# A change to a kernel

A Trainium2 kernel in raw Bass. Each change is traced through the code before it is run; then its result is given, and at the end why.

## The inputs

From the reference program:

~~~python
kernel_name = 'mk_flamingo_gated_d2_seqx_r8_cc55f9'
~~~

The reference program's inputs, by name, type and shape:

~~~text
x: float32 [16, 128, 128]
ctx_1024: float32 [16, 128, 128]
mask_BxS2_bf0: bool [16, 128]
g_xattn: float32 [2]
g_ffn: float32 [2]
L0_xattn_Wq: float32 [128, 128]
L0_xattn_bq: float32 [128]
L0_xattn_Wk: float32 [128, 128]
L0_xattn_bk: float32 [128]
L0_xattn_Wv: float32 [128, 128]
L0_xattn_bv: float32 [128]
L0_xattn_Wo: float32 [128, 128]
L0_xattn_bo: float32 [128]
L0_ffn_shared_up: float32 [1, 128, 512]
L0_ffn_shared_down: float32 [1, 512, 128]
L0_ffn_routed_up: float32 [8, 128, 512]
L0_ffn_routed_down: float32 [8, 512, 128]
L0_ffn_router_w: float32 [128, 8]
L1_xattn_Wq: float32 [128, 1024]
L1_xattn_Wk: float32 [128, 1024]
L1_xattn_Wv: float32 [128, 1024]
L1_xattn_Wo: float32 [1024, 128]
L1_xattn_bo: float32 [128]
L1_ffn_gate_w: float32 [8, 128]
L1_ffn_gate_b: float32 [8]
L1_ffn_w1: float32 [8, 512, 128]
L1_ffn_b1: float32 [8, 512]
L1_ffn_w2: float32 [8, 128, 512]
L1_ffn_b2: float32 [8, 128]
~~~

## The kernel

This version passes the check below. Parts that the changes do not touch are left out, as marked.

~~~python
from contextlib import ExitStack
import numpy as np
import concourse.bass as bass
from concourse import mybir
F32 = mybir.dt.float32
U8 = mybir.dt.uint8
I32 = mybir.dt.int32
ALU = mybir.AluOpType
ACT = mybir.ActivationFunctionType
AX = mybir.AxisListType.X
B, S, D = 16, 128, 128
HEADS = 16
DK = D // HEADS
DH = 64
INNER = HEADS * DH
F = 512
FC = F // 128
E = 8
G = 4
U = HEADS // G
PAIRS = B // 2
GROUPS = 4
GB = B // GROUPS
GT = GB * S
R = 8
ROW = D + 2
NTILES = [(uses * B * S + E * 127) // 128 for uses in (2, 1)]
EPS = 1e-5
FMAX = float(np.finfo(np.float32).max)
class Tools:
    def __init__(self, nc, ctx, tag, used):
        self.nc, self.ctx, self.tag, self.used = nc, ctx, tag, used
    def sb(self, name, shape, dt=F32):
        return self.ctx.enter_context(self.nc.sbuf_tensor(f"{self.tag}_{name}", shape, dt))
    def ps(self, name, shape, dt=F32):
        return self.ctx.enter_context(self.nc.psum_tensor(f"{self.tag}_{name}", shape, dt))
    def sem(self, name):
        self.used.append(self.nc.alloc_semaphore(f"{self.tag}_{name}"))
        return self.used[-1]
# ... lines 40 to 43 left out
def start_phase(nc, k, w):
    with ExitStack() as ctx:
        t = Tools(nc, ctx, "start", k.used)
        loaded = t.sem("loaded")
        x_loaded = t.sem("x_loaded")
        tanh_done = t.sem("tanh_done")
        block = ctx.enter_context(nc.Block())
        @block.sync
        def _(sp):
            sp.dma_start(k.x[:, :, :], w["xr"]).then_inc(x_loaded, 16)
            sp.dma_start(k.graw[:, 0:2], w["g_xattn"].partition_broadcast(128)).then_inc(loaded, 16)
            sp.dma_start(k.graw[:, 2:4], w["g_ffn"].partition_broadcast(128)).then_inc(loaded, 16)
            sp.dma_start(k.ident[:, :], w["ident"]).then_inc(loaded, 16)
            for layer, slots in enumerate(k.slots):
                sp.dma_start(slots.bitcast(I32), w[f"padding{layer}"]).then_inc(k.slots_set, 16)
# ... lines 59 to 64 left out
        def _(dve):
            nc.vector.memset(k.half[:, :], -0.5)
# ... lines 67 to 80 left out
    nc.vector.scalar_tensor_tensor(out=k.var[:, :], in0=k.diff[:, :], scalar=0.25, in1=k.var[:, :],
                                   op0=ALU.mult, op1=ALU.add).then_inc(ready, 1)
def attention_phase(nc, k, w, layer):
    first = layer == 0
    scale = float(np.float32(1.0) / np.sqrt(np.float32(DK if first else DH)))
    earlier = list(k.used)
    OC = 1 if first else HEADS * DH // 128
# ... lines 88 to 96 stand in the diff
            ones = t.sb("ones", [128, G, U, G, DK])
# ... lines 98 to 108 stand in the diff
        if first:
            qT = [t.sb(f"qT{i}", [128, U, S]) for i in range(2)]
            kraw = [t.sb(f"kraw{i}", [128, S]) for i in range(2)]
            kT = [t.sb(f"kT{i}", [128, G, S]) for i in range(2)]
            v = [t.sb(f"v{i}", [128, G, U, G, DK]) for i in range(2)]
        else:
            qT = [t.sb(f"qT{i}", [128, HEADS, S]) for i in range(2)]
            v = [t.sb(f"v{i}", [128, INNER]) for i in range(2)]
            bias = [t.sb(f"bias{i}", [128, S]) for i in range(2)]
        oT = [t.sb(f"oT{i}", [128, OC, S]) for i in range(2)]
        probs = [t.sb(f"probs{i}", [128, G, S]) for i in range(2 * U)]
        top = [t.sb(f"top{i}", [128, G]) for i in range(2 * U)]
        total = [t.sb(f"total{i}", [128, G]) for i in range(2 * U)]
        inv = [t.sb(f"inv{i}", [128, G]) for i in range(2 * U)]
        pT = [t.sb(f"pT{i}", [128, G, S]) for i in range(2)]
        sc_ps = [t.ps(f"sc_ps{i}", [128, G, S]) for i in range(2)]
        t_ps = [t.ps(f"t_ps{i}", [128, G, S]) for i in range(2)]
        q_ps = t.ps("q_ps", [128, G, S])
# ... lines 127 to 133 stand in the diff
        rstd_ready = t.sem("rstd_ready")
        base_own = t.sem("base_own")
        base_ready = t.sem("base_ready")
        xn_ready, xnT_made, xnT_ready = t.sem("xn_ready"), t.sem("xnT_made"), t.sem("xnT_ready")
        q_made, q_ready = t.sem("q_made"), t.sem("q_ready")
        v_made, v_ready = t.sem("v_made"), t.sem("v_ready")
        sc_made, top_ready, shifted = t.sem("sc_made"), t.sem("top_ready"), t.sem("shifted")
        exp_done, pT_made, pT_ready = t.sem("exp_done"), t.sem("pT_made"), t.sem("pT_ready")
        o_made, o_ready = t.sem("o_made"), t.sem("o_ready")
        y_made, x_ready, stats_ready = t.sem("y_made"), t.sem("x_ready"), t.sem("stats_ready")
        if first:
            zeros_set, ones_set = t.sem("zeros_set"), t.sem("ones_set")
            k_made, kraw_ready, k_ready = t.sem("k_made"), t.sem("kraw_ready"), t.sem("k_ready")
# ... lines 147 to 158 stand in the diff
            return 2 * i + par + ahead, (par + ahead) % 2
        def turns(i, par, ahead):
# ... lines 161 to 175 stand in the diff
                sp.dma_start(ctxT[par][:, :], w["ctxT"][par]).then_inc(ctx_in[par], 16)
            for dst, src in experts:
                sp.dma_start(dst, src).then_inc(k.w_in[layer], 16)
            for dst, src in biases:
                sp.dma_start(dst, src).then_inc(k.bias_in, 16)
            with sp.Fori(1, PAIRS) as i:
                for par in range(2):
                    b, _p = batch(i, par)
                    if first:
                        sp.wait_ge(v_made, b - 1)
# ... lines 186 to 192 stand in the diff
                b, q = batch(i, par, ahead)
                pe.wait_ge(xn_ready, b + 1)
                if not (isinstance(b, int) and b == 0):
                    pe.wait_ge(q_ready, QE * b)
                nc.tensor.transpose(q_ps[:, 0, :], xn[q][:, :], k.ident[:, :]).then_inc(xnT_made, 1)
            def project_q(i, par, ahead, g):
                b, q = batch(i, par, ahead)
                pe.wait_ge(xnT_ready, b + 1)
                if first:
                    nc.tensor.matmul(q_ps[:, 0, :], wq[:, :], xnT[q][:, :], start=True, stop=True).then_inc(q_made, 1)
                    return
                if g or not (isinstance(b, int) and b == 0):
                    pe.wait_ge(q_ready, QE * b + g)
                for hh in range(G):
                    mm = nc.tensor.matmul(q_ps[:, hh, :], wqk[:, G * g + hh, :], xnT[q][:, :], start=True, stop=True)
                mm.then_inc(q_made, 1)
            def project_k(i, par, ahead):
                b, q = batch(i, par, ahead)
                pe.wait_ge(ctx_in[q], 16 * (turns(i, par, ahead) + 1))
                if not (isinstance(b, int) and b == 0):
                    pe.wait_ge(v_ready, b)
                nc.tensor.matmul(kv_ps[:, 0, :], wk[:, :], ctxT[q][:, :], start=True, stop=True).then_inc(k_made, 1)
            def project_v(i, par, ahead, half):
                b, q = batch(i, par, ahead)
                if first:
                    pe.wait_ge(kraw_ready, b + 1)
                    nc.tensor.matmul(kv_ps[:, 0, :], ctxT[q][:, :], wv[:, :], start=True, stop=True).then_inc(v_made, 1)
                    return
                pe.wait_ge(ctx_in[q], 16 * (turns(i, par, ahead) + 1))
                if half or not (isinstance(b, int) and b == 0):
                    pe.wait_ge(v_ready, VE * b + half)
                nc.tensor.matmul(kv_ps[:, :, :].rearrange("p a b -> p (a b)"), ctxT[q][:, :],
                                 wv[:, half * 512:half * 512 + 512], start=True, stop=True).then_inc(v_made, 1)
            def scores(i, par, ahead, g):
                b, q = batch(i, par, ahead)
                if first:
                    pe.wait_ge(q_ready, b + 1)
                    pe.wait_ge(k_ready, b + 1)
                else:
                    pe.wait_ge(q_ready, QE * b + g + 1)
                    pe.wait_ge(ctx_in[q], 16 * (turns(i, par, ahead) + 1))
                if g >= 2 or not (isinstance(b, int) and b == 0):
                    pe.wait_ge(shifted if first else masked, U * b + g - 1)
                if first:
                    nc.tensor.matmul(sc_ps[g % 2][:, :, :].rearrange("p a b -> p (a b)"), qT[q][:, g, :],
                                     kT[q][:, :, :].rearrange("p a b -> p (a b)"), start=True, stop=True).then_inc(sc_made, 1)
                    return
                for hh in range(G):
                    mm = nc.tensor.matmul(sc_ps[g % 2][:, hh, :], qT[q][:, G * g + hh, :], ctxT[q][:, :],
                                          start=True, stop=True)
                mm.then_inc(sc_made, 1)
            def turn_probs(i, par, g):
# ... lines 245 to 248 left out
                for hh in range(G):
                    mm = nc.tensor.transpose(t_ps[g % 2][:, hh, :], probs[U * q + g][:, hh, :], k.ident[:, :])
                mm.then_inc(pT_made, 1)
            def values(i, par, ahead, g):
                b, q = batch(i, par, ahead)
                pe.wait_ge(pT_ready, U * b + g + 1)
                pe.wait_ge(v_ready, VE * b + VE)
                if first:
                    if g == 0 and not (isinstance(b, int) and b == 0):
                        pe.wait_ge(o_ready, b)
                    elif g == 0:
                        pe.wait_ge(ones_set, G)
                    for hh in range(G):
                        mm = nc.tensor.matmul(o_ps[32 * g:32 * g + 32, 0, :],
                                              v[q][:, hh, g, :, :].rearrange("p a b -> p (a b)"),
                                              pT[g % 2][:, hh, :], start=(hh == 0), stop=(hh == G - 1))
                    for hh in range(G):
                        mm = nc.tensor.matmul(o_ps[32 * g:32 * g + 32, 1, :],
                                              ones[:, hh, g, :, :].rearrange("p a b -> p (a b)"),
                                              pT[g % 2][:, hh, :], start=(hh == 0), stop=(hh == G - 1))
                else:
                    if g or not (isinstance(b, int) and b == 0):
                        pe.wait_ge(o_ready, U * b + g)
                    for hh in range(G):
                        h = G * g + hh
                        r = 64 * (hh % 2)
                        mm = nc.tensor.matmul(o_ps[r:r + 64, hh // 2, :], v[q][:, DH * h:DH * h + DH],
                                              pT[g % 2][:, hh, :], start=True, stop=True)
                mm.then_inc(o_made, 1)
            def project_out(i, par, ahead):
# ... lines 279 to 282 left out
                elif first:
                    pe.wait_ge(bo_full, 1)
                for c in range(OC):
                    mm = nc.tensor.matmul(y_ps[:, 0, :], oT[q][:, c, :], wo[:, c, :], start=(c == 0), stop=(c == OC - 1))
                mm.then_inc(y_made, 1)
            def pair(i, is_first, is_last):
                for par in range(2):
                    has_before = not (is_first and par == 0)
                    has_next = not (is_last and par == 1)
                    for g in range(U):
# ... lines 293 to 295 left out
                        elif has_before:
                            values(i, par, -1, U - 1)
                        if g == 0 and not is_last:
                            x_transpose(i, par, 2)
                        if g == 1 and has_before:
                            project_out(i, par, -1)
                        if g == 1 and has_next:
                            project_v(i, par, 1, 0)
                        if g == 2 and has_next and not first:
                            project_v(i, par, 1, 1)
                        if not is_last:
                            if first:
                                if g == 1:
                                    project_q(i, par, 2, 0)
                                if g == 2:
                                    project_k(i, par, 2)
                            else:
                                if g:
                                    project_q(i, par, 2, g - 1)
                                if g == 3:
                                    project_q(i, par, 2, 3)
                        if g < U - 1:
                            if has_next:
                                scores(i, par, 1, g + 1)
# ... lines 320 to 349 stand in the diff
                pair(i, False, False)
            pair(PAIRS - 1, False, True)
            values(PAIRS, 0, -1, U - 1)
# ... lines 353 to 371 stand in the diff
                    act.wait_ge(o_made, U * (b - 1))
                if first:
                    dst = v[q][:, :, :, :, :].rearrange("p h u c d -> p (h u c d)")
                    out = bass.AP(tensor=dst.tensor, offset=dst.offset,
                                  ap=[dst.ap[0], [D + DK, G], [G * DK, U], [1, DK]])
                    src = kv_ps[:, 0, :].rearrange("p (u h d) -> p h u d", u=U, h=G)
# ... lines 378 to 385 stand in the diff
                    if not (isinstance(i, int) and i == 0 and ahead == 0):
                        act.wait_ge(sc_made, U * (b - 1))
                    for u in range(U):
                        r = 32 * u
                        last = nc.scalar.activation(qT[q][r:r + 32, u, :], q_ps[r:r + 32, 0, :], ACT.Identity,
                                                    bias=bqkv[r:r + 32, 0:1])
                    last.then_inc(q_ready, 1)
# ... lines 393 to 399 stand in the diff
                p = probs[U * q + g][:, :, :]
                nc.scalar.activation(p, p, ACT.Exp, scale=scale).then_inc(exp_done, 1)
            def take_pT(i, par, g):
                b, q = batch(i, par)
                act.wait_ge(pT_made, U * b + g + 1)
                if g >= 2 or not (isinstance(b, int) and b == 0):
                    act.wait_ge(o_made, U * b + g - 1)
                nc.scalar.activation(pT[g % 2][:, :, :], t_ps[g % 2][:, :, :], ACT.Copy).then_inc(pT_ready, 1)
            def pair(i, is_first, is_last):
                for par in range(2):
                    has_next = not (is_last and par == 1)
                    for g in range(U):
                        take_pT(i, par, g)
                        if g == 0 and not is_last:
                            take_xnT(i, par, 2)
                        if g == 1 and has_next:
                            take_v(i, par, 1, 0)
                        if g == 2 and has_next and not first:
                            take_v(i, par, 1, 1)
                        if not is_last:
                            if first:
                                if g == 1:
                                    take_q(i, par, 2, 0)
                                if g == 2:
                                    take_k(i, par, 2)
                            else:
                                if g:
                                    take_q(i, par, 2, g - 1)
                                if g == 3:
# ... lines 429 to 452 stand in the diff
            pair(PAIRS - 1, False, True)
        @block.gpsimd
        def _(pool):
            if first:
                for q in range(2):
                    nc.gpsimd.memset(v[q][:, :, :, :, :], 0.0).then_inc(zeros_set, 1)
            pool.wait_ge(var_ready, 1)
            nc.gpsimd.tensor_tensor(k.rstd[:, :], k.var[:, :], k.half[:, :], ALU.pow).then_inc(rstd_ready, 1)
            pool.wait_ge(weights, 16 * NW)
            if first:
# ... lines 463 to 465 left out
                for hh in range(G):
                    nc.gpsimd.memset(ones[:, hh, :, hh, :], 1.0).then_inc(ones_set, 1)
            nc.gpsimd.tensor_scalar(bo[:, :], bo[:, :], k.tg[:, gate:gate + 1], None, ALU.mult).then_inc(base_own, 1)
            pool.wait_ge(base_own, 2 if first else 1)
            nc.gpsimd.tensor_tensor(k.base[:, :, :], k.x[:, :, :], rows(bo[:, :], B), ALU.add).then_inc(base_ready, 1)
            def mask_k(i, par, ahead):
# ... lines 472 to 475 left out
                nc.gpsimd.tensor_tensor(kT[q][:, :, :], rows(kraw[q][:, :], G), wide(headmask[:, :], S),
                                        ALU.mult).then_inc(k_ready, 1)
            def normalize(i, par, ahead, g):
# ... lines 479 to 481 left out
                nc.gpsimd.tensor_tensor(p, p, wide(inv[U * q + g][:, :], S), ALU.mult).then_inc(probs_ready, 1)
            def pair(i, is_last):
                for par in range(2):
                    has_next = not (is_last and par == 1)
                    for g in range(U):
                        if first:
                            pass
                        elif g == 0:
                            normalize(i, par, 0, U - 1)
                        elif has_next:
# ... lines 492 to 504 left out
        def _(dve):
            def norm(i, par, ahead):
                b, q = batch(i, par, ahead)
                if not (isinstance(i, int) and i == 0 and ahead == 0):
                    dve.wait_ge(xnT_made, b - 1)
# ... lines 510 to 513 left out
                nc.vector.tensor_scalar(xn[q][:, :], x, mean, rstd, ALU.subtract, ALU.mult).then_inc(xn_ready, 1)
            def make_bias(i, par, ahead):
# ... lines 516 to 518 left out
                nc.vector.scalar_tensor_tensor(out=bias[q][:, :], in0=hidden[:, b, :], scalar=-FMAX,
                                               in1=causal[:, :], op0=ALU.mult, op1=ALU.min).then_inc(bias_ready, 1)
            def find_top(i, par, ahead, g):
# ... lines 522 to 527 left out
                if first:
                    nc.vector.tensor_reduce(top[U * q + g][:, :], sc_ps[g % 2][:, :, :], AX, ALU.max).then_inc(top_ready, 1)
                else:
                    dve.wait_ge(bias_ready, b + 1)
                    nc.vector.tensor_tensor(p, sc_ps[g % 2][:, :, :], rows(bias[q][:, :], G), ALU.add).then_inc(masked, 1)
                    dve.wait_ge(masked, n + 1)
                    nc.vector.tensor_reduce(top[U * q + g][:, :], p, AX, ALU.max).then_inc(top_ready, 1)
            def shift(i, par, ahead, g):
# ... lines 536 to 538 left out
                src = sc_ps[g % 2][:, :, :] if first else p
                nc.vector.tensor_tensor(p, src, wide(top[U * q + g][:, :], S), ALU.subtract).then_inc(shifted, 1)
# ... lines 541 to 548 left out
            def take_o(i, par, ahead, g):
# ... lines 550 to 553 left out
                if first:
                    nc.vector.reciprocal(oinv[q][:, :], o_ps[:, 1, :]).then_inc(oinv_ready, 1)
                    dve.wait_ge(oinv_ready, b + 1)
                    nc.vector.tensor_tensor(oT[q][:, 0, :], o_ps[:, 0, :], oinv[q][:, :], ALU.mult).then_inc(o_ready, 1)
                else:
                    nc.vector.tensor_copy(oT[q][:, 2 * g:2 * g + 2, :], o_ps[:, 0:2, :]).then_inc(o_ready, 1)
            def finish(i, par, ahead):
                b, q = batch(i, par, ahead)
                dve.wait_ge(y_made, b + 1)
                nc.vector.scalar_tensor_tensor(out=k.x[:, b, :], in0=y_ps[:, 0, :], scalar=k.tg[:, gate:gate + 1],
# ... lines 564 to 568 left out
            def pair(i, is_first, is_last):
                for par in range(2):
                    has_before = not (is_first and par == 0)
                    has_next = not (is_last and par == 1)
                    for g in range(U):
# ... lines 574 to 579 left out
                        elif g == 0:
                            add_up(i, par, 0, U - 1)
                        elif has_next:
# ... lines 583 to 587 left out
                        elif g == 0:
                            invert(i, par, 0, U - 1)
                        elif has_next:
# ... lines 591 to 594 left out
                        else:
                            if g:
                                take_o(i, par, 0, g - 1)
                            elif has_before:
# ... lines 599 to 606 left out
            if first:
                for q in range(2):
                    last = nc.vector.memset(qT[q][:, :, :], 0.0)
                last.then_inc(zeros_set, 1)
                dve.wait_ge(weights, 16 * NW)
                nc.vector.tensor_scalar(bv[:, :], k.ident[:, :], 0.0, bqkv[:, 2:3], ALU.mult, ALU.add).then_inc(bv_ready, 1)
                dve.wait_ge(bv_made, 1)
                nc.vector.tensor_tensor(bo[:, :], y_ps[:, 0, :], bo[:, :], ALU.add).then_inc(bo_full, 1)
            dve.wait_ge(weights, 16 * NW)
# ... lines 616 to 637 left out
def experts_phase(nc, k, w, layer):
    first = layer == 0
    gate = 2 + layer
    PICKS = 2 if first else 1
    NT = NTILES[layer]
    tg = k.tg[:, gate:gate + 1]
    slots_dram, out_dram = k.slots[layer], k.outs[layer]
    with ExitStack() as ctx:
        t = Tools(nc, ctx, f"ffn{layer}", k.used)
# ... lines 647 to 650 left out
        before = t.sb("before", [128, 128])
        ones = t.sb("ones", [128, 128])
        ids = t.sb("ids", [128, PICKS, B], I32)
        rowbuf = [t.sb(f"rowbuf{p}", [128, B, ROW]) for p in range(PICKS)]
        xn = [t.sb(f"xn{i}", [128, D]) for i in range(2)]
        xrT = [t.sb(f"xrT{i}", [128, S]) for i in range(2)]
        if first:
# ... lines 658 to 663 stand in the diff
        pr, o1, o2, tmp = (t.sb(n, [128, B, E]) for n in ("pr", "o1", "o2", "tmp"))
        top, total, m1, i1, m2, i2 = (t.sb(n, [128, B]) for n in ("top", "total", "m1", "i1", "m2", "i2"))
        uses = t.sb("uses", [128, B, E])
        count = t.sb("count", [128, E, B])
        upto = [t.sb(f"upto{i}", [128, E, B]) for i in range(2)]
        tiles = t.sb("tiles", [128, E])
# ... lines 670 to 680 left out
        bank = [t.ps(f"bank{i}", [128, 512]) for i in range(8)]
        tr_ps = bank[6][:, 0:128]
        lg_ps = bank[7][:, 0:B * E].rearrange("p (b e) -> p b e", e=E)
        rank_ps = bank[5][:, 0:B * E]
        count_ps = bank[5][:, 128:128 + B * E]
        sup_ps, sdn_ps = bank[0:4], bank[4:6]
        up_ps, turn_ps, y_ps = bank[0:2], bank[2:4], bank[4:6]
        consts, shared_in = t.sem("consts"), t.sem("shared_in")
        norm_own, var_ready, rstd_ready = t.sem("norm_own"), t.sem("var_ready"), t.sem("rstd_ready")
        xn_ready, xnT_made, xr_ready = t.sem("xn_ready"), t.sem("xnT_made"), t.sem("xr_ready")
        rows_ready, lg_made, shifted, e_ready, own = (t.sem(n) for n in ("rows_ready", "lg_made", "shifted", "e_ready", "own"))
# ... lines 692 to 697 stand in the diff
        puts_begun = t.sem("puts_begun")
        tile_out = [t.sem(f"tile_out{i}") for i in range(R)]
        xt_made, xt_ready, up_made, h_ready, turned, hT_ready, y_made, y_ready = (
            t.sem(n) for n in ("xt_made", "xt_ready", "up_made", "h_ready", "turned", "hT_ready", "y_made", "y_ready"))
        z_in = [t.sem(f"z_in{g}") for g in range(GROUPS)]
        z1_added, z_added, stats_ready, stored = t.sem("z1_added"), t.sem("z_added"), t.sem("stats_ready"), t.sem("stored")
# ... lines 704 to 716 left out
        def _(sp):
            loads = [(router[:, :], w[f"router{layer}"]), (iota[:, :], w["iota"].partition_broadcast(128)),
                     (iota_tile[:, :], w["iota_tile"][0:NT].partition_broadcast(128)),
                     (edges[:, :], w["edges"].partition_broadcast(128)), (before[:, :], w["before"]),
                     (ones[:, :], w["ones"]), (ids[:, :, :], w["ids"][:, 0:PICKS, :])]
            if not first:
                loads += [(router_b[:, :], w["router_b1"].partition_broadcast(128))]
            for dst, src in loads:
                sp.dma_start(dst, src).then_inc(consts, 16)
# ... lines 726 to 731 stand in the diff
                    sp.wait_ge(tile_out[r], 16 * i)
                sp.dma_start(xin[r][:, :], slots_dram[tile]).then_inc(tile_in[r], 16)
            all_tiles(load, sp)
            for r in range(R):
                sp.wait_ge(tile_out[r], 16 * len(range(r, NT, R)))
            for g in range(GROUPS):
                for p in range(PICKS):
                    src = out_dram[p * B + GB * g:p * B + GB * g + GB].rearrange("b s d -> s b d")
                    sp.dma_start(z[:, p, GB * g:GB * g + GB, :], src).then_inc(z_in[g], 16)
            if not first:
                for g in range(GROUPS):
                    sp.wait_ge(z_added, g + 1)
                    sp.dma_start(w["out"][:, GB * g:GB * g + GB, :], k.x[:, GB * g:GB * g + GB, :]).then_inc(stored, 16)
                sp.wait_ge(stored, 16 * GROUPS)
        @block.tensor
        def _(pe):
            def turn_pair(i, is_first):
                for par in range(2):
                    b = 2 * i + par
                    pe.wait_ge(xn_ready, b + 1)
                    if not (is_first and par == 0):
                        pe.wait_ge(xr_ready, b)
                    nc.tensor.transpose(tr_ps, xn[par][:, :], k.ident[:, :]).then_inc(xnT_made, 1)
# ... lines 755 to 760 left out
            def shared_up(g):
                pe.wait_ge(xT_ready, GB * (g + 1))
                for c in range(FC):
                    if g:
                        pe.wait_ge(sh_ready, FC * (g - 1) + c + 1)
                    nc.tensor.matmul(sup_ps[c][:, :], sup[:, 128 * c:128 * c + 128],
                                     xT[:, GB * g:GB * g + GB, :].rearrange("p a b -> p (a b)"),
                                     start=True, stop=True).then_inc(sup_made, 1)
            def shared_down(g):
# ... lines 770 to 772 left out
                for s in range(GB):
                    for c in range(FC):
                        mm = nc.tensor.matmul(sdn_ps[g % 2][:, 128 * s:128 * s + 128], shT[g % 2][:, c, S * s:S * s + S],
                                              sdown[:, c, :], start=(c == 0), stop=(c == FC - 1))
                mm.then_inc(sdn_made, 1)
# ... lines 778 to 782 left out
            if first:
                pe.wait_ge(shared_in, 32)
                shared_up(0)
                shared_up(1)
                ranks()
                shared_down(0)
                pe.wait_ge(slots_ready, PICKS)
                for g in range(1, GROUPS):
# ... lines 791 to 796 stand in the diff
            pe.wait_ge(plan_ready, 1)
            pe.wait_ge(k.w_in[layer], 32)
            def turn_x(tile, i, r):
                pe.wait_ge(tile_in[r], 16 * (i + 1))
                if not (isinstance(tile, int) and tile == 0):
                    pe.wait_ge(xt_ready, tile)
                nc.tensor.transpose(tr_ps, xin[r][:, 0:D], k.ident[:, :]).then_inc(xt_made, 1)
# ... lines 804 to 812 left out
            def turn_h(tile, r):
# ... lines 814 to 816 left out
                for c in range(FC):
                    mm = nc.tensor.transpose(turn_ps[r % 2][:, 128 * c:128 * c + 128], h[r % 2][:, 128 * c:128 * c + 128], k.ident[:, :])
                mm.then_inc(turned, 1)
            def down(tile, r):
# ... lines 821 to 824 left out
                for c in range(FC):
                    mm = nc.tensor.matmul(y_ps[r % 2][:, 0:D], hT[r % 2][:, c, :], k.wdn[:, e, c, :], start=(c == 0), stop=(c == FC - 1))
                mm.then_inc(y_made, 1)
# ... lines 828 to 842 left out
        def _(act):
            def take(b, par, is_first):
                act.wait_ge(xnT_made, b + 1)
# ... lines 846 to 849 left out
                nc.scalar.activation(xrT[par][:, :], tr_ps, ACT.Copy).then_inc(xr_ready, 1)
# ... lines 851 to 855 left out
            act.wait_ge(shifted, 1)
            nc.scalar.activation(pr[:, :, :], pr[:, :, :], ACT.Exp).then_inc(e_ready, 1)
            if first:
                for g in range(GROUPS):
                    if g >= 2:
                        act.wait_ge(sdn_made, g - 1)
# ... lines 862 to 867 stand in the diff
                    act.wait_ge(up_made, tile - 1)
                nc.scalar.activation(xt[r % 2][:, :], tr_ps, ACT.Copy).then_inc(xt_ready, 1)
            def hidden(tile, r):
                act.wait_ge(turned, tile + 1)
                if not (isinstance(tile, int) and tile < 2):
                    act.wait_ge(y_made, tile - 1)
                nc.scalar.activation(hT[r % 2][:, :, :].rearrange("p c s -> p (c s)"), turn_ps[r % 2][:, :],
                                     ACT.Gelu if first else ACT.Relu).then_inc(hT_ready, 1)
            def step(tile, i, r, is_first):
                if left(tile) >= 3:
                    take_x(tile + 3, r + 3)
                if left(tile) >= 1:
                    hidden(tile + 1, r + 1)
            for r in range(3):
                take_x(r, r)
            hidden(0, 0)
            all_tiles(step, act)
        @block.gpsimd
        def _(pool):
            pool.wait_ge(var_ready, 1)
            nc.gpsimd.tensor_tensor(k.rstd[:, :], k.var[:, :], k.half[:, :], ALU.pow).then_inc(rstd_ready, 1)
# ... lines 889 to 914 left out
        def _(dve):
# ... lines 916 to 918 left out
            def norm(i, is_first):
                for par in range(2):
                    b = 2 * i + par
                    if not is_first:
                        dve.wait_ge(xnT_made, b - 1)
                    mean = k.mean[:, b:b + 1] if isinstance(b, int) else k.mean[:, bass.ds(b, 1)]
                    rstd = k.rstd[:, b:b + 1] if isinstance(b, int) else k.rstd[:, bass.ds(b, 1)]
                    V.tensor_scalar(xn[par][:, :], k.x[:, b, :], mean, rstd, ALU.subtract, ALU.mult).then_inc(xn_ready, 1)
# ... lines 927 to 1035 left out
            def take_y(tile, i, r, is_first):
# ... lines 1037 to 1041 left out
                if first:
                    dve.wait_ge(tile_in[r], 16 * (i + 1))
                    V.tensor_scalar(y[r][:, :], y_ps[r % 2][:, 0:D], xin[r][:, D + 1:D + 2], None, ALU.mult).then_inc(y_ready, 1)
                else:
                    V.tensor_tensor(y[r][:, :], y_ps[r % 2][:, 0:D], k.b2[:, e, :], ALU.add).then_inc(y_ready, 1)
# ... lines 1047 to 1070 left out
def flamingo(nc, w):
    with ExitStack() as ctx:
        t = Tools(nc, ctx, "kept", [])
        k = Kept()
        k.used = []
        k.x = t.sb("x", [128, B, D])
        k.base = t.sb("base", [128, B, D])
        k.ident = t.sb("ident", [128, 128])
        k.graw = t.sb("graw", [128, 4])
        k.tg = t.sb("tg", [128, 4])
# ... lines 1081 to 1086 stand in the diff
        k.w_in = [t.sem(f"w_in{i}") for i in range(2)]
        k.bias_in = t.sem("bias_in")
        k.slots = [nc.dram_tensor(f"slots{i}", (NTILES[i], 128, ROW), F32, kind="Internal").ap() for i in range(2)]
        k.outs = [nc.dram_tensor(f"outs{i}", ((2 - i) * B + NTILES[i], S, D), F32, kind="Internal").ap() for i in range(2)]
        k.slots_set = t.sem("slots_set")
        start_phase(nc, k, w)
        for layer in range(2):
            attention_phase(nc, k, w, layer)
            experts_phase(nc, k, w, layer)
def kernel(x, ctx_1024, mask_BxS2_bf0, g_xattn, g_ffn, L0_xattn_Wq, L0_xattn_bq, L0_xattn_Wk, L0_xattn_bk,
# ... lines 1097 to 1103 left out
    head = np.arange(128) // DK % G
    padding = [np.zeros((n, 128, ROW), np.int32) for n in NTILES]
    for layer in range(2):
        padding[layer][:, :, D] = (2 - layer) * B * S + np.arange(128 * NTILES[layer]).reshape(-1, 128)
    data = {
        "xr": a(x).transpose(1, 0, 2),
        "ctxT": a(ctx_1024).transpose(0, 2, 1),
        "mask": a(mask_BxS2_bf0),
        "g_xattn": a(g_xattn), "g_ffn": a(g_ffn),
        "ident": np.eye(128, dtype=np.float32),
        "headmask": (head[:, None] == np.arange(G)[None]).astype(np.float32),
        "causal": np.where(np.arange(S)[None] > np.arange(S)[:, None], np.float32(-FMAX), np.float32(0)),
        "iota": np.arange(E, dtype=np.float32),
        "wq0": a(L0_xattn_Wq).T, "wk0": a(L0_xattn_Wk).T, "wv0": a(L0_xattn_Wv).T,
        "bqkv0": np.stack([a(L0_xattn_bq), a(L0_xattn_bk), a(L0_xattn_bv)], 1),
        "wo0": a(L0_xattn_Wo).T[:, None], "bo0": a(L0_xattn_bo),
        "wqT1": a(L1_xattn_Wq).reshape(D, HEADS, DH).transpose(2, 1, 0),
        "wkT1": a(L1_xattn_Wk).reshape(D, HEADS, DH).transpose(2, 1, 0),
        "wv1": a(L1_xattn_Wv),
        "wo1": a(L1_xattn_Wo).reshape(INNER // 128, 128, D).transpose(1, 0, 2), "bo1": a(L1_xattn_bo),
# ... lines 1124 to 1135 left out
        "ids": (np.arange(S)[:, None, None] + 128 * (np.arange(2)[None, :, None] * B + np.arange(B)[None, None])).astype(np.int32),
# ... lines 1137 to 1144 left out
    w["out"] = nc.dram_tensor("out", (S, B, D), F32, kind="ExternalOutput").ap()
# ... lines 1146 to 1148 left out
~~~

## The check

Each version is built for the chip and then run in the instruction-level simulator with its race detector on. The run must end, and the outputs must be finite and agree with the reference within bounds. A version can fail by a data race, a semaphore race, a deadlock, NaN or inf, wrong values, a read of memory that it has not written, or a refusal by the build. The simulator fills memory that was never written with NaN and refuses most reads of bytes that still belong to an earlier tile. The race detector takes semaphore waits and drains, with what follows from them, as order. Queue order serves between TensorE's matmuls and transposes, except in the row-tile case below; on another engine it does not order a compute instruction's write after an earlier compute instruction's read, whatever the distance. It also counts as data races, when nothing orders them, two engines on one PSUM bank and 32-partition quadrant, reads included; two matmuls from different row tiles of one tiling mode into one bank and quadrant; and two Pool instructions in which different Q7 cores both read or both write the same 16 partitions, the cores being counted from each operand's start partition. A wait on an engine's compute instruction covers its earlier compute instructions. Most reads of SBUF or PSUM bytes last written under another tensor's name are refused, padding included.

## Change 1, to the kernel above

~~~diff
--- before.py
+++ after.py
@@ -88,9 +88,9 @@
     gate = 2 * 0 + layer
     with ExitStack() as ctx:
         t = Tools(nc, ctx, f"att{layer}", k.used)
-        wo = t.sb("wo", [128, OC, D])
-        bo = t.sb("bo", [128, D])
         if first:
+            wo = t.sb("wo", [128, OC, D])
+            bo = t.sb("bo", [128, D])
             wq, wk, wv = t.sb("wq", [128, D]), t.sb("wk", [128, D]), t.sb("wv", [128, D])
             bqkv = t.sb("bqkv", [128, 3])
             headmask = t.sb("headmask", [128, G])
@@ -98,11 +98,7 @@
             bv = t.sb("bv", [128, S])
             oinv = [t.sb(f"oinv{i}", [128, S]) for i in range(2)]
         else:
-            wqT, wkT = t.sb("wqT", [DH, HEADS, D]), t.sb("wkT", [DH, HEADS, D])
-            wv = t.sb("wv", [128, INNER])
-            wqk = t.sb("wqk", [128, HEADS, D])
-            causal = t.sb("causal", [128, S])
-            hidden = t.sb("hidden", [128, B, S], U8)
+            wo, bo, wv, wqk, causal, hidden = k.wo1, k.bo1, k.wv1, k.wqk, k.causal, k.hidden
         ctxT = [t.sb(f"ctxT{i}", [128, S]) for i in range(2)]
         xn = [t.sb(f"xn{i}", [128, D]) for i in range(2)]
         xnT = [t.sb(f"xnT{i}", [128, S]) for i in range(2)]
@@ -127,7 +123,7 @@
         kv_ps = t.ps("kv_ps", [128, G, S])
         o_ps = t.ps("o_ps", [128, G, S])
         y_ps = t.ps("y_ps", [128, G, S])
-        weights = t.sem("weights")
+        weights = t.sem("weights") if first else k.att1_in
         ctx_in = [t.sem(f"ctx_in{i}") for i in range(2)]
         norm_own = t.sem("norm_own")
         var_ready = t.sem("var_ready")
@@ -147,12 +143,12 @@
             oinv_ready = t.sem("oinv_ready")
             bv_ready, bv_made, bo_full = t.sem("bv_ready"), t.sem("bv_made"), t.sem("bo_full")
         else:
-            wqk_made, wqk_ready = t.sem("wqk_made"), t.sem("wqk_ready")
             bias_ready, masked = t.sem("bias_ready"), t.sem("masked")
             total_ready, inv_ready, probs_ready = t.sem("total_ready"), t.sem("inv_ready"), t.sem("probs_ready")
         if not first:
             nc.clear_and_free_semaphores(earlier)
         block = ctx.enter_context(nc.Block())
+        spread = [q_ps, kv_ps, o_ps, y_ps]
         QE = 1 if first else U
         VE = 1 if first else 2
         def batch(i, par, ahead=0):
@@ -161,15 +157,11 @@
             return i + (par + ahead) // 2
         @block.sync
         def _(sp):
-            loads = [(wo[:, :, :], w[f"wo{layer}"]), (bo[:, :], w[f"bo{layer}"].partition_broadcast(128))]
-            if first:
-                loads += [(wq[:, :], w["wq0"]), (wk[:, :], w["wk0"]), (wv[:, :], w["wv0"]),
-                          (bqkv[:, :], w["bqkv0"]), (headmask[:, :], w["headmask"])]
-            else:
-                loads += [(wqT[:, :, :], w["wqT1"]), (wkT[:, :, :], w["wkT1"]), (wv[:, :], w["wv1"]),
-                          (causal[:, :], w["causal"]), (hidden[:, :, :], w["mask"].partition_broadcast(128))]
-            for dst, src in loads:
-                sp.dma_start(dst, src).then_inc(weights, 16)
+            if first:
+                for dst, src in [(wq[:, :], w["wq0"]), (wk[:, :], w["wk0"]), (wv[:, :], w["wv0"]), (bqkv[:, :], w["bqkv0"]),
+                                 (headmask[:, :], w["headmask"]), (wo[:, :, :], w["wo0"]),
+                                 (bo[:, :], w["bo0"].partition_broadcast(128))]:
+                    sp.dma_start(dst, src).then_inc(weights, 16)
             experts = [(k.wup[:, :, :], w[f"up{layer}"]), (k.wdn[:, :, :, :], w[f"down{layer}"])]
             biases = [] if first else [(k.b1[:, :, :], w["b1"].partition_broadcast(128)), (k.b2[:, :, :], w["b2"].partition_broadcast(128))]
             for par in range(2):
@@ -186,7 +178,7 @@
                     else:
                         sp.wait_ge(sc_made, U * (b - 1))
                     sp.dma_start(ctxT[par][:, :], w["ctxT"][b]).then_inc(ctx_in[par], 16)
-        NW = 7 if first else 7
+        NW = 7 if first else 5
         @block.tensor
         def _(pe):
             def x_transpose(i, par, ahead):
@@ -320,30 +312,46 @@
                         elif not is_last:
                             scores(i, par, 2, 0)
             pe.wait_ge(weights, 16 * NW)
-            if not first:
-                for g in range(U):
-                    if g >= 2:
-                        pe.wait_ge(wqk_ready, g - 1)
-                    for hh in range(G):
-                        h = G * g + hh
-                        mm = nc.tensor.matmul(sc_ps[g % 2][:, hh, :], wqT[:, h, :], wkT[:, h, :], start=True, stop=True)
-                    mm.then_inc(wqk_made, 1)
-                pe.wait_ge(wqk_ready, U)
-            else:
+            if first:
                 pe.wait_ge(bv_ready, 1)
                 nc.tensor.matmul(y_ps[:, 0, :], bv[:, :], wo[:, 0, :], start=True, stop=True).then_inc(bv_made, 1)
                 pe.wait_ge(zeros_set, 3)
-            for par in range(2):
-                x_transpose(0, par, 0)
-                for g in range(QE):
-                    project_q(0, par, 0, g)
-                if first:
+                for par in range(2):
+                    x_transpose(0, par, 0)
+                    project_q(0, par, 0, 0)
                     project_k(0, par, 0)
-                if par == 0:
-                    for half in range(VE):
-                        project_v(0, par, 0, half)
-            for g in range(U):
-                scores(0, 0, 0, g)
+                    if par == 0:
+                        project_v(0, par, 0, 0)
+                for g in range(U):
+                    scores(0, 0, 0, g)
+            else:
+                pe.wait_ge(k.wqk_ready, U)
+                for par in range(2):
+                    pe.wait_ge(xn_ready, par + 1)
+                    nc.tensor.transpose(t_ps[0][:, par, :], xn[par][:, :], k.ident[:, :]).then_inc(xnT_made, 1)
+                def first_q(b, g):
+                    pe.wait_ge(xnT_ready, b + 1)
+                    if b and g in (1, 2):
+                        pe.wait_ge(v_ready, g)
+                    elif b:
+                        pe.wait_ge(q_ready, g + 1)
+                    for hh in range(G):
+                        mm = nc.tensor.matmul(spread[g][:, hh, :], wqk[:, G * g + hh, :], xnT[b][:, :], start=True, stop=True)
+                    mm.then_inc(q_made, 1)
+                def first_v(half):
+                    pe.wait_ge(ctx_in[0], 16)
+                    pe.wait_ge(q_ready, half + 2)
+                    nc.tensor.matmul(spread[1 + half][:, :, :].rearrange("p a b -> p (a b)"), ctxT[0][:, :],
+                                     wv[:, half * 512:half * 512 + 512], start=True, stop=True).then_inc(v_made, 1)
+                for g in range(U):
+                    first_q(0, g)
+                for half in range(VE):
+                    scores(0, 0, 0, half)
+                    first_v(half)
+                for g in range(U):
+                    first_q(1, g)
+                    if g < 2:
+                        scores(0, 0, 0, g + 2)
             scores(0, 1, 0, 0)
             pair(0, True, False)
             with pe.Fori(1, PAIRS - 1) as i:
@@ -353,19 +361,19 @@
             project_out(PAIRS, 0, -1)
         @block.scalar
         def _(act):
-            def take_xnT(i, par, ahead):
+            def take_xnT(i, par, ahead, src=q_ps[:, 0, :]):
                 b, q = batch(i, par, ahead)
                 act.wait_ge(xnT_made, b + 1)
                 if not (isinstance(i, int) and i == 0 and ahead == 0):
                     act.wait_ge(q_made, QE * (b - 1))
-                nc.scalar.activation(xnT[q][:, :], q_ps[:, 0, :], ACT.Copy).then_inc(xnT_ready, 1)
+                nc.scalar.activation(xnT[q][:, :], src, ACT.Copy).then_inc(xnT_ready, 1)
             def take_k(i, par, ahead):
                 b, q = batch(i, par, ahead)
                 act.wait_ge(k_made, b + 1)
                 if not (isinstance(i, int) and i == 0 and ahead == 0):
                     act.wait_ge(k_ready, b - 1)
                 nc.scalar.activation(kraw[q][:, :], kv_ps[:, 0, :], ACT.Identity, bias=bqkv[:, 1:2]).then_inc(kraw_ready, 1)
-            def take_v(i, par, ahead, half):
+            def take_v(i, par, ahead, half, bank=kv_ps):
                 b, q = batch(i, par, ahead)
                 act.wait_ge(v_made, VE * b + half + 1)
                 if not (isinstance(i, int) and i == 0 and par + ahead < 2):
@@ -378,8 +386,8 @@
                     nc.scalar.activation(out, src, ACT.Copy).then_inc(v_ready, 1)
                 else:
                     nc.scalar.activation(v[q][:, half * 512:half * 512 + 512],
-                                         kv_ps[:, :, :].rearrange("p a b -> p (a b)"), ACT.Copy).then_inc(v_ready, 1)
-            def take_q(i, par, ahead, g):
+                                         bank[:, :, :].rearrange("p a b -> p (a b)"), ACT.Copy).then_inc(v_ready, 1)
+            def take_q(i, par, ahead, g, bank=q_ps):
                 b, q = batch(i, par, ahead)
                 act.wait_ge(q_made, QE * b + g + 1)
                 if first:
@@ -393,7 +401,7 @@
                     return
                 if not (isinstance(i, int) and i == 0 and ahead == 0):
                     act.wait_ge(sc_made, U * (b - 2) + g + 1)
-                nc.scalar.activation(qT[q][:, G * g:G * g + G, :], q_ps[:, :, :], ACT.Copy).then_inc(q_ready, 1)
+                nc.scalar.activation(qT[q][:, G * g:G * g + G, :], bank[:, :, :], ACT.Copy).then_inc(q_ready, 1)
             def exponentials(i, par, ahead, g):
                 b, q = batch(i, par, ahead)
                 act.wait_ge(shifted, U * b + g + 1)
@@ -429,24 +437,27 @@
                                     take_q(i, par, 2, 3)
                         if has_next:
                             exponentials(i, par, 1, g)
-            if not first:
-                for g in range(U):
-                    act.wait_ge(wqk_made, g + 1)
-                    nc.scalar.activation(wqk[:, G * g:G * g + G, :], sc_ps[g % 2][:, :, :], ACT.Copy).then_inc(wqk_ready, 1)
-            else:
+            if first:
                 act.wait_ge(weights, 16 * NW)
                 act.wait_ge(zeros_set, 3)
-            for par in range(2):
-                take_xnT(0, par, 0)
-                for g in range(QE):
-                    take_q(0, par, 0, g)
-                if first:
+                for par in range(2):
+                    take_xnT(0, par, 0)
+                    take_q(0, par, 0, 0)
                     take_k(0, par, 0)
-                if par == 0:
-                    for half in range(VE):
-                        take_v(0, par, 0, half)
-            for g in range(U):
-                exponentials(0, 0, 0, g)
+                    if par == 0:
+                        take_v(0, par, 0, 0)
+                for g in range(U):
+                    exponentials(0, 0, 0, g)
+            else:
+                for par in range(2):
+                    take_xnT(0, par, 0, t_ps[0][:, par, :])
+                for g in range(U):
+                    take_q(0, 0, 0, g, spread[g])
+                for half in range(VE):
+                    take_v(0, 0, 0, half, spread[1 + half])
+                for g in range(U):
+                    take_q(0, 1, 0, g, spread[g])
+                    exponentials(0, 0, 0, g)
             pair(0, True, False)
             with act.Fori(1, PAIRS - 1) as i:
                 pair(i, False, False)
@@ -658,6 +669,7 @@
             xT = t.sb("xT", [128, B, S])
             sup, sdown = t.sb("sup", [128, F]), t.sb("sdown", [128, FC, D])
             shT = [t.sb(f"shT{i}", [128, FC, GT]) for i in range(2)]
+            wqT, wkT = t.sb("wqT", [DH, HEADS, D]), t.sb("wkT", [DH, HEADS, D])
         else:
             router_b = t.sb("router_b", [128, E])
             weight = t.sb("weight", [128, B])
@@ -692,6 +704,7 @@
         uses_ready, rank_made, slots_ready, ids_set, scattered, plan_ready = (
             t.sem(n) for n in ("uses_ready", "rank_made", "slots_ready", "ids_set", "scattered", "plan_ready"))
         if first:
+            qk_in, wqk_made = t.sem("qk_in"), t.sem("wqk_made")
             xT_ready, sup_made, sh_ready, sdn_made, sdn_taken = (
                 t.sem(n) for n in ("xT_ready", "sup_made", "sh_ready", "sdn_made", "sdn_taken"))
         tile_in = [t.sem(f"tile_in{i}") for i in range(R)]
@@ -726,6 +739,12 @@
             if first:
                 sp.dma_start(sup[:, :], w["shared_up"]).then_inc(shared_in, 16)
                 sp.dma_start(sdown[:, :, :], w["shared_down"]).then_inc(shared_in, 16)
+                for dst, src in [(wqT[:, :, :], w["wqT1"]), (wkT[:, :, :], w["wkT1"])]:
+                    sp.dma_start(dst, src).then_inc(qk_in, 16)
+                for dst, src in [(k.wv1[:, :], w["wv1"]), (k.wo1[:, :, :], w["wo1"]),
+                                 (k.bo1[:, :], w["bo1"].partition_broadcast(128)), (k.causal[:, :], w["causal"]),
+                                 (k.hidden[:, :, :], w["mask"].partition_broadcast(128))]:
+                    sp.dma_start(dst, src).then_inc(k.att1_in, 16)
             sp.wait_ge(scattered, 16 * PICKS * B)
             def load(tile, i, r, is_first):
                 if not is_first:
@@ -791,6 +810,13 @@
                     if g + 1 < GROUPS:
                         shared_up(g + 1)
                     shared_down(g)
+                pe.wait_ge(qk_in, 32)
+                for u in range(U):
+                    for hh in range(G):
+                        mm = nc.tensor.matmul(sup_ps[u][:, D * hh:D * hh + D], wqT[:, G * u + hh, :], wkT[:, G * u + hh, :],
+                                              start=True, stop=True)
+                    mm.then_inc(wqk_made, 1)
+                pe.wait_ge(k.wqk_ready, U)
                 pe.wait_ge(sdn_taken, GROUPS)
             else:
                 ranks()
@@ -862,6 +888,10 @@
                     for c in range(FC):
                         act.wait_ge(sup_made, FC * g + c + 1)
                         nc.scalar.activation(shT[g % 2][:, c, :], sup_ps[c][:, :], ACT.Gelu).then_inc(sh_ready, 1)
+                for u in range(U):
+                    act.wait_ge(wqk_made, u + 1)
+                    nc.scalar.activation(k.wqk[:, G * u:G * u + G, :].rearrange("p h d -> p (h d)"), sup_ps[u][:, :],
+                                         ACT.Copy).then_inc(k.wqk_ready, 1)
             def take_x(tile, r):
                 act.wait_ge(xt_made, tile + 1)
                 if not (isinstance(tile, int) and tile < 2):
@@ -1081,6 +1111,12 @@
         k.half = t.sb("half", [128, B])
         k.stats = t.sb("stats", [128, B, 6])
         k.mean, k.diff, k.var, k.rstd = (t.sb(n, [128, B]) for n in ("mean", "diff", "var", "rstd"))
+        k.wo1, k.bo1 = t.sb("wo1", [128, INNER // 128, D]), t.sb("bo1", [128, D])
+        k.wv1 = t.sb("wv1", [128, INNER])
+        k.wqk = t.sb("wqk", [128, HEADS, D])
+        k.causal = t.sb("causal", [128, S])
+        k.hidden = t.sb("hidden", [128, B, S], U8)
+        k.att1_in, k.wqk_ready = t.sem("att1_in"), t.sem("wqk_ready")
         k.wup = t.sb("wup", [128, E, F])
         k.wdn = t.sb("wdn", [128, E, FC, D])
         k.b1, k.b2 = t.sb("b1", [128, E, F]), t.sb("b2", [128, E, D])
~~~

### Trace

1. Hunks in order.
 - Attention allocations: layer 1 takes `wo, bo, wv, wqk, causal, hidden` from `k`; `wqT`, `wkT` leave.
 - `weights` becomes `k.att1_in` in layer 1; `wqk_made`, `wqk_ready` leave; `spread = [q_ps, kv_ps, o_ps, y_ps]` is added.
 - Sync: layer 1 loses its seven weight loads; `NW` goes 7 to 5.
 - Tensor start-up, layer 1: transposes into `t_ps[0][:, par, :]`, `first_q`, `first_v`, interleaved `scores`.
 - Scalar: `take_xnT`, `take_v`, `take_q` gain a source; start-up reordered.
 - Experts layer 0: `wqT`, `wkT`, `qk_in`, `wqk_made`; seven loads; product matmuls into `sup_ps[u]`; Scalar copies into `k.wqk`.
 - Kept: six tensors and `att1_in`, `wqk_ready`.

2. Space. Kept tensors grow by 4096 + 512 + 4096 + 8192 + 512 + 2048 = 19456 bytes per partition, to about 90 KB. Experts layer 0 gains 2 × 8192. Its printed large tensors are rowbuf 16640, xT 8192, sup and sdown 4096, shT 16384, and wqT with wkT 16384. The remaining ring buffers are partly in unprinted lines, so an exact total cannot be formed. With reasonable sizes for those the sum is near 195 KB, below the roughly 208 KiB that remain usable. No refusal is shown.

3. Could the clear reset the new semaphores? `earlier = list(k.used)` is what gets cleared. `att1_in` and `wqk_ready` come from `Tools(nc, ctx, "kept", [])`, whose list is not `k.used = []`. They keep their values into layer 1. `att1_in` receives five DMAs, 80 in all, and `16 * NW` with `NW = 5` is 80. `wqk_ready` reaches 4 and is waited at `U` = 4. `qk_in` reaches 32, matching its wait. The counts agree.

4. Experts layer 0, banks 0 to 3. Could the new products write `sup_ps[u]` while Scalar still reads the last Gelu input? `shared_down(3)` precedes them on the PE; its waits are left out, though it reads the `shT` that these Gelus fill. After the products, `pe.wait_ge(k.wqk_ready, U)` holds the PE until all four copies have read the banks, before `up_ps` and `turn_ps` reuse them. Operands have K = 64 from partition 0, M = 128, and N = 128 at columns 128·hh. Each product is a lone matmul, so a later start clears bits and not data. Scalar waits `wqk_made >= u + 1` on each. The 512 columns are written under the name `k.wqk` before attention reads them.

5. Reads of the moved weights. In layer 1 the PE keeps `pe.wait_ge(weights, 16 * NW)` and adds `pe.wait_ge(k.wqk_ready, U)`. Pool and Vector keep printed waits on `weights`. Writers and readers use the same tensor objects, so names agree. Pool scales `bo` in place after its wait.

6. Layer 1 start-up transposes. The PE runs, for par 0 and 1:
 `pe.wait_ge(xn_ready, par + 1)`
 `nc.tensor.transpose(t_ps[0][:, par, :], ...).then_inc(xnT_made, 1)`.
 `t_ps[0]` is `[128, G, S]` fp32: 4 × 128 × 4 = 2048 bytes, exactly one bank. Both transposes write it, at columns 0 to 127 and 128 to 255, over all four quadrants.
 Scalar runs `take_xnT(0, 0, 0, t_ps[0][:, 0, :])`. For b = 0 it executes `act.wait_ge(xnT_made, 1)`; the `q_made` wait is skipped because i = 0 and ahead = 0. It then reads `t_ps[0][:, 0, :]`.
 Question: what holds that read apart from the second transpose?

7. The second transpose waits only for `xn_ready >= 2`, a Vector increment. In `norm`, the wait on `xnT_made` is skipped for i = 0, ahead = 0, and no printed line there depends on `xnT_ready`. The PE takes no wait on `xnT_ready` before the second transpose; the first is in `first_q(0, 0)`, later on the queue. On the other side, Scalar waits for `xnT_made >= 1`, not 2, so its first read may start once only the first transpose has completed. The PE's write to columns 128 to 255 and Scalar's read of columns 0 to 127 are therefore unordered in either direction.
 Disjoint columns do not help: the Trainium skill's PSUM page says two engines touching one bank and 32-partition quadrant at once collide even at different addresses, and that the hardware does not arbitrate. The replaced start-up avoided this because `x_transpose` for b = 1 waited on `q_ready`, and Scalar's `q_ready` follows its `take_xnT`. That wait went away with the removed path.

8. Remaining start-up. `first_q(0, g)` fills four distinct banks after `xnT_ready >= 1`. `first_v(0)` waits `q_ready >= 2`, so `spread[1]` has been read; `first_v(1)` waits 3 for `spread[2]`. `first_q(1, 0..3)` waits for `q_ready` 1, `v_ready` 1, `v_ready` 2 and `q_ready` 4, each matching its bank's last Scalar reader. `scores(0, 0, 0, 2)` waits `masked >= 1` and the next `masked >= 2`, which free `sc_ps[0]` and `sc_ps[1]`. These banks close.

9. Deadlock: Scalar takes `take_q(0, 1, 0, 0)` and then the first exponential, which needs `shifted` 1 from scores 0, issued before `first_q(1, 0)`. PE waits in this stretch need at most `q_ready` 4, `v_ready` 2 and `masked` 2, all reachable from earlier work; Vector's start-up order is left out. No cycle appears. Later writes to `o_ps`, `kv_ps` and `y_ps` follow `pT_ready >= 1`, which Scalar issues after all its start-up reads.

10. Weighing. The weights' move, the counts and the spread banks hold on the printed lines. The pair of transposes in `t_ps[0]` leaves a Tensor write and a Scalar read of one bank and quadrant without order, independent of any loop value. A detector that orders by waits should report it when layer 1 starts, before any value is compared. The forecast is a data race on PSUM.

Verdict before the run: it fails with a data race (chance of passing: 4 in 100).

### Result

The version failed with a data race.

~~~text
PsumBankConflict: PSUM bank conflict (core 0): Activation READ(att1_t_ps0) and the earlier PE WRITE(att1_t_ps0) both use PSUM bank 2, partitions 0-31, and nothing orders them: the earlier instruction is PE instruction #1435 and engine Activation is only synchronized with PE instructions through #1434.
Prior Instruction I-4301 :  PE Matmult wait:S[att1_xn_ready]>=2 out=[dt.float32@att1_t_ps0_set+128:[[512, 128], [1, 128]]] in=[dt.float32@kept_ident_set:[[128, 128], [1, 128]], dt.float32@att1_xn1_set:[[128, 128], [1, 128]]] start_tensor_calc=True stop_tensor_calc=True is_transpose=True tile_size=(128, 128) tile_position=(0, 0)  update:S[att1_xnT_made]++1
Current Instruction I-5124 : ACT Activation wait:S[att1_xnT_made]>=1 out=[dt.float32@att1_xnT0_set:[[128, 128], [1, 128]]] in=[dt.float32@att1_t_ps0_set:[[512, 128], [1, 128]], 0, 1, 0] func=ActivationFunctionType.Copy  update:S[att1_xnT_ready]++1
~~~

## Trying a fix

Trace steps 6 and 7 found this fault: PE #1435 is the transpose waiting on xn_ready >= 2 and writing att1_t_ps0 at +128, while Activation's read waits only for xnT_made >= 1, covering #1434. The two transposes need separate banks; t_ps[par] supplies them without another wait.

~~~diff
--- before.py
+++ after.py
@@ -329,5 +329,5 @@
                 for par in range(2):
                     pe.wait_ge(xn_ready, par + 1)
-                    nc.tensor.transpose(t_ps[0][:, par, :], xn[par][:, :], k.ident[:, :]).then_inc(xnT_made, 1)
+                    nc.tensor.transpose(t_ps[par][:, 0, :], xn[par][:, :], k.ident[:, :]).then_inc(xnT_made, 1)
                 def first_q(b, g):
                     pe.wait_ge(xnT_ready, b + 1)
@@ -451,5 +451,5 @@
             else:
                 for par in range(2):
-                    take_xnT(0, par, 0, t_ps[0][:, par, :])
+                    take_xnT(0, par, 0, t_ps[par][:, 0, :])
                 for g in range(U):
                     take_q(0, 0, 0, g, spread[g])
~~~

Each transpose now has a whole bank, and Scalar reads it after xnT_made 1 or 2. The first turn_probs into either bank likely follows an exponential that Scalar issues after both reads, though its wait is left out. Counts and space stay unchanged. The spread banks close on the printed waits, and x_transpose for batch 2 waits for q_ready 8. A second fault in the left-out Vector start-up remains the main risk; a pass is expected. Chance of passing: 90 in 100.

The patched version passed the check.

The pass confirms that separate banks remove the conflict and that no second fault shows in the simulator; the patched version was not run on a chip. The patch cures the fault. It adds no wait and gives up no overlap or part of the change, only the packing of both transposes into one bank. No other printed place needs mending. The forecast's `turn_probs` order and Vector start-up rest on left-out lines, as it said.

## Why change 1 failed

The check's rule decides it: two engines on one PSUM bank and quadrant need an order, reads included, whatever the columns. Before the change, batch 1's `x_transpose` waited for `q_ready` 4, raised after Scalar's `take_xnT`. A chip run is exposed too (not run): by the Trainium skill's PSUM page such a meeting is not arbitrated, raises `PSUM_COLLISION`, and can give the reader wrong data.

The trace in hindsight. Steps 6 and 7 decided it, and they hold.

Step 9 is incomplete in "PE waits in this stretch need at most `q_ready` 4, `v_ready` 2 and `masked` 2": the stretch also waits for `xn_ready` 2, `xnT_ready` 2 and `ctx_in[0]` 16, and the `scores(0, 1, 0, 0)` that closes the start-up waits for `q_ready` 5, `masked` 3 and `ctx_in[1]` 16, above the stated maxima. The patched version ends, so the conclusion stands.

Steps 4 and 9 rest partly on left-out waits, and step 2 guesses the unprinted buffers ("reasonable sizes"). The patched version, which changes only the transpose bank, settles the open doubts on space, deadlock, the reuse of the `sup_ps` banks and the `spread` banks as far as the check goes.

To carry over. When two engines use one PSUM bank and quadrant, check that each access of one is ordered against each access of the other, directly or through other waits. Here the first read had to come after the second PE write, or that write after the read; disjoint columns do not separate engines.
